# A change to a kernel

A Trainium2 kernel in Tile. Each change is traced through the code before it is run; then its result is given, and at the end why.

## The inputs

From the reference program:

~~~python
kernel_name = 'mk_decoder_preln_d2_seqx_r8_2d64e8'
~~~

The reference program's inputs, by name, type and shape:

~~~text
x: float32 [32, 64, 128]
ctx_512: float32 [32, 64, 64]
itok_BxS2xS_0_7: int32 [32, 64, 64]
L0_attn_wq: float32 [128, 128]
L0_attn_bq: float32 [128]
L0_attn_wk: float32 [128, 128]
L0_attn_bk: float32 [128]
L0_attn_wv: float32 [128, 128]
L0_attn_bv: float32 [128]
L0_attn_wo: float32 [128, 128]
L0_attn_bo: float32 [128]
L0_xattn_Wq: float32 [128, 1024]
L0_xattn_Wk: float32 [64, 1024]
L0_xattn_Wv: float32 [64, 1024]
L0_xattn_Wo: float32 [1024, 128]
L0_xattn_bo: float32 [128]
L0_ffn_W1: float32 [128, 32]
L0_ffn_b1: float32 [32]
L0_ffn_W2: float32 [32, 8]
L0_ffn_b2: float32 [8]
L0_ffn_Wa: float32 [8, 128, 512]
L0_ffn_Wb: float32 [8, 512, 128]
L1_attn_Wq: float32 [128, 128]
L1_attn_Wk: float32 [128, 128]
L1_attn_Wv: float32 [128, 128]
L1_attn_Wo: float32 [128, 128]
L1_attn_norm_w: float32 [16]
L1_xattn_proj_in: float32 [8, 256, 128]
L1_xattn_proj_out: float32 [8, 128, 256]
L1_ffn_Wr: float32 [128, 16]
L1_ffn_br: float32 [16]
L1_ffn_W1: float32 [16, 128, 512]
L1_ffn_W3: float32 [16, 128, 512]
L1_ffn_W2: float32 [16, 512, 128]
L1_ffn_gamma: float32 [16, 128]
L1_ffn_beta: float32 [16, 128]
~~~

## The kernel

This version passes the check below. Parts that the changes do not touch are left out, as marked.

~~~python
from contextlib import ExitStack
import concourse.bass as bass
import concourse.tile as tile
from concourse import mybir
from concourse.masks import make_identity
from concourse._compat import with_exitstack
F32 = mybir.dt.float32
I32 = mybir.dt.int32
U32 = mybir.dt.uint32
AF = mybir.ActivationFunctionType
ALU = mybir.AluOpType
AX = mybir.AxisListType
PSUM = bass.MemoryType.PSUM
P = 128
D = 128
B, S = 32, 64
T = B * S
NG = 4
GT = 4
NT = NG * GT
GN = GT * P
EPS = 1e-5
@with_exitstack
def decoder_kernel(ctx: ExitStack, tc: tile.TileContext, a: dict, out: bass.AP):
    nc = tc.nc
    V, A, G, PE = nc.vector, nc.scalar, nc.gpsimd, nc.tensor
    const = ctx.enter_context(tc.tile_pool(name="const", bufs=1))
    small = ctx.enter_context(tc.tile_pool(name="small", bufs=3))
    act = ctx.enter_context(tc.tile_pool(name="act", bufs=2))
    ps1 = ctx.enter_context(tc.tile_pool(name="ps1", bufs=4, space=PSUM))
    ps2 = ctx.enter_context(tc.tile_pool(name="ps2", bufs=2, space=PSUM))
    def bank():
        return ps1.tile([P, 512], F32, tag="b1", name="b1")
    def bank2():
        return ps2.tile([P, 1024], F32, tag="b2", name="b2")
    def v3(ap, n):
        return ap.rearrange("p (a b) -> p a b", a=n)
    def load(name, shape, src, eng=None):
        t = const.tile(shape, F32, tag=name, name=name)
        (eng or nc.sync).dma_start(t, src)
        return t
    def column(name):
        ap = a[name]
        return load(name, [ap.shape[0], 1], ap.unsqueeze(1))
    def bcast(name, eng=None):
        ap = a[name]
        return load(name, [P, ap.shape[0]], ap.partition_broadcast(P), eng)
    x = []
    for g in range(NG):
        xg = const.tile([P, GT, D], F32, tag=f"x{g}", name=f"x{g}")
# ... lines 51 to 71 left out
    gate_w = load(
        "gate_w", [P, NT, 64], a["ctx_sk"].rearrange("(t p) k -> p t k", p=P)
    )
    gate_i = const.tile([P, NT, 64], I32, tag="gate_i", name="gate_i")
# ... lines 76 to 79 left out
    ident = const.tile([P, P], F32, tag="ident", name="ident")
    make_identity(nc, ident)
    nhalf = const.tile([P, 32], F32, tag="nhalf", name="nhalf")
    G.memset(nhalf, -0.5)
    def keep(ap, pattern, base, mult, op=ALU.is_ge):
        G.affine_select(
            out=ap, in_=ap, compare_op=op, fill=0.0, base=base,
            pattern=pattern, channel_multiplier=mult,
        )
    def block_mask(name, nblk, width, size):
        m = const.tile([P, nblk, width], F32, tag=name, name=name)
        G.memset(m, 1.0)
        keep(m, [[-size, nblk], [0, width]], 0, 1)
        keep(m, [[size, nblk], [0, width]], size - 1, -1)
        return m
# ... lines 95 to 97 left out
    causal = const.tile([P, P], F32, tag="causal", name="causal")
# ... lines 99 to 101 left out
    def before(n):
        m = const.tile([P, n, n], F32, tag=f"before{n}", name=f"before{n}")
        G.memset(m, 1.0)
        keep(m, [[1, n], [-1, n]], 0, 0, ALU.is_gt)
        return m
    before8 = before(8)
    def rsqrt(dst, src, n, scale=1.0):
        G.tensor_scalar(dst, src, scale, EPS, ALU.mult, ALU.add)
        G.tensor_tensor(dst, dst, nhalf[:, :n], ALU.pow)
    def moments(src):
        st = small.tile([P, GT, 6], F32, tag="st", name="st")
        mv = small.tile([P, GT, 2], F32, tag="mv", name="mv")
        for t in range(GT):
            V.bn_stats(st[:, t, :], src[:, t, :])
        for t in range(GT):
            V.bn_aggr(mv[:, t, :], st[:, t, :])
        rs = small.tile([P, GT], F32, tag="rs", name="rs")
        rsqrt(rs, mv[:, :, 1], GT)
        return mv, rs
    def normalised(g):
        mv, rs = moments(x[g])
        xn = act.tile([P, GT, D], F32, tag="xn", name="xn")
        for t in range(GT):
            V.tensor_scalar(
                xn[:, t, :], x[g][:, t, :], mv[:, t, 0:1], rs[:, t : t + 1],
                ALU.subtract, ALU.mult,
            )
        return xn
    def turned(xn, xT=None):
        pt = bank()
        for t in range(GT):
            PE.transpose(pt[:, t * P : (t + 1) * P], xn[:, t, :], ident)
        if xT is None:
            xT = act.tile([P, GN], F32, tag="xT", name="xT", bufs=3)
        A.copy(xT, pt)
        return xT
    def layernorm(g):
        xn = normalised(g)
        return xn, turned(xn)
    background = []
    def advance():
        while background:
            if next(background[0], StopIteration) is StopIteration:
                background.pop(0)
            else:
                return
    def over_tiles(ap, n=GT):
        return ap.unsqueeze(1).to_broadcast([P, n, ap.shape[1]])
    def add_to_x(g, psum):
        V.tensor_tensor(x[g], v3(psum, GT), x[g], ALU.add)
    def softmax_numerator(lg, n, e):
        mx = small.tile([P, n], F32, tag=f"mx{e}", name="mx")
        V.tensor_reduce(mx, lg, AX.X, ALU.max)
        V.tensor_tensor(
            lg, lg, mx.unsqueeze(2).to_broadcast([P, n, e]), ALU.subtract
        )
        A.activation(lg, lg, AF.Exp)
    def top_weights(w, p, n, e, k, below):
# ... lines 160 to 162 left out
        rank = act.tile(shape, F32, tag="rank", name="rank", bufs=1)
        eq = act.tile(shape, F32, tag="eq", name="eq", bufs=1)
        V.tensor_tensor(rank, other, own, ALU.is_gt)
        V.tensor_tensor(eq, other, own, ALU.is_equal)
        V.tensor_tensor(eq, eq, below.unsqueeze(1).to_broadcast(shape), ALU.mult)
        V.tensor_tensor(rank, rank, eq, ALU.add)
        rk = small.tile([P, n, e], F32, tag=f"rk{e}", name="rk")
        V.tensor_reduce(rk, rank, AX.X, ALU.add)
        V.scalar_tensor_tensor(w, rk, k - 0.5, p, ALU.is_lt, ALU.mult)
        tot = small.tile([P, n], F32, tag=f"tot{e}", name="tot")
# ... lines 173 to 176 left out
    def l0_attn():
        with tc.tile_pool(name="la", bufs=2) as la:
            def fm(dst, e, r):
                V.scalar_tensor_tensor(dst, e, 1.0, r, ALU.min, ALU.add)
            def project(g):
                _, xT = layernorm(g)
                G.tensor_tensor(x[g], x[g], over_tiles(l0_bo), ALU.add)
                pq = bank()
                PE.matmul(pq, l0_wq, xT, start=True, stop=True)
                pkv = bank2()
                for t in range(GT):
                    PE.matmul(
                        pkv[:, t * 256 : (t + 1) * 256],
                        xT[:, t * P : (t + 1) * P], l0_wkv, start=True, stop=True,
                    )
                kvb = la.tile([P, GT, 256], F32, tag="kvb", name="kvb")
                V.tensor_tensor(kvb, v3(pkv, GT), over_tiles(l0_bkv), ALU.add)
                qe = la.tile([P, GN], F32, tag="qe", name="qe")
                A.activation(qe, pq, AF.Exp, bias=l0_bq)
                qr = la.tile([P, GN], F32, tag="qr", name="qr")
                A.activation(qr, pq, AF.Relu, bias=l0_bq)
                ke = la.tile([P, GT, D], F32, tag="ke", name="ke")
                A.activation(ke, kvb[:, :, 0:D], AF.Exp)
                kr = la.tile([P, GT, D], F32, tag="kr", name="kr")
                G.tensor_scalar(kr, kvb[:, :, 0:D], 0.0, None, ALU.max)
                va = la.tile([P, GT, D + 1], F32, tag="va0", name="va0")
                G.memset(va[:, :, D : D + 1], 1.0)
                A.copy(va[:, :, 0:D], kvb[:, :, D : 2 * D])
                kf = la.tile([P, GT, D], F32, tag="kf", name="kf")
                fm(kf, ke, kr)
                qf = la.tile([P, GN], F32, tag="qf", name="qf")
                fm(qf, qe, qr)
                return qf, kf, va
            def summed(qf, kf, va):
                kvm = []
                for j in range(2):
# ... lines 213 to 219 left out
                    m = la.tile([P, GT, D + 16], F32, tag=f"kvm{j}", name=f"kvm{j}")
# ... lines 221 to 229 left out
            def attend(g, qf, kvm):
# ... lines 231 to 238 left out
                z = la.tile([P, GT, 16], F32, tag="z", name="z")
                V.tensor_scalar(z, po[:, :, D : D + 16], 1e-6, None, ALU.add)
                V.reciprocal(z, z)
                o = la.tile([P, GT, 16, 8], F32, tag="o0", name="o0")
# ... lines 243 to 248 left out
            def project_out(g, o):
# ... lines 250 to 255 left out
                oT = la.tile([P, GN], F32, tag="oT", name="oT")
# ... lines 257 to 277 left out
    def x0_load(pool):
# ... lines 279 to 283 left out
        ):
            raw0[name] = pool.tile(shape, F32, tag=f"x0_{name}", name=f"x0_{name}")
# ... lines 286 to 291 left out
    def x0_products():
        with tc.tile_pool(name="xp", bufs=1) as xp:
            x0_wq, x0_wk, x0_wv, x0_wo = (raw0[n] for n in ("wq", "wk", "wv", "wo"))
            wqT = xp.tile([P, 8, D], F32, tag="wqT", name="wqT")
            wkT = xp.tile([P, 8, 64], F32, tag="wkT", name="wkT")
            wvT = xp.tile([P, 8, 64], F32, tag="wvT", name="wvT")
# ... lines 298 to 329 left out
    def x0_context(n):
        for h in range(2 * n, 2 * n + 2):
            pt = bank()
            for i in range(4):
                PE.transpose(pt[:, i * P : (i + 1) * P], ctx_km[:, 4 * h + i, :], ident)
            (A.copy if h % 2 else V.tensor_copy)(ctx_mk[:, 4 * h : 4 * h + 4, :], v3(pt, 4))
    def l0_xattn():
        with tc.tile_pool(name="xa", bufs=2) as xa:
            def project(g):
                _, xT = layernorm(g)
                G.tensor_tensor(x[g], x[g], over_tiles(x0_bo), ALU.add)
                qT = xa.tile([P, 8, GN], F32, tag="qT", name="qT")
                for c in range(8):
                    pq = bank()
                    PE.matmul(
                        pq, x0_a[:, c].rearrange("p r k -> p (r k)"), xT, start=True, stop=True
                    )
                    (V.tensor_copy if c % 4 == 3 else A.copy)(qT[:, c, :], pq)
                return qT
            def scores(i, qT):
# ... lines 350 to 359 left out
                mx = small.tile([P, 16], F32, tag="smx", name="smx")
                V.tensor_reduce(mx, ps3, AX.X, ALU.max)
                e = xa.tile([P, 16, 64], F32, tag="e", name="e", bufs=4)
# ... lines 363 to 366 left out
                sm = small.tile([P, 16], F32, tag="ssm", name="ssm")
# ... lines 368 to 373 left out
            def values(i, pr):
                pT = xa.tile([P, 8, P], F32, tag="pT", name="pT")
                uT = xa.tile([P, 8, P], F32, tag="uT", name="uT")
# ... lines 377 to 381 left out
                for j in range(2):
# ... lines 383 to 385 left out
                    if j:
                        V.tensor_copy(uT[:, :, n], pu)
                    else:
                        A.copy(uT[:, :, n], pu)
                py = bank()
# ... lines 391 to 394 left out
            qTs, held = {0: project(0)}, {}
            for i in range(NT + 2):
                if i < NT:
                    if i % GT == 1 and i // GT + 1 < NG:
                        qTs[i // GT + 1] = project(i // GT + 1)
# ... lines 400 to 406 left out
    def down(h, w, nf):
        py = v3(bank(), GT)
        for t in range(GT):
            for c in range(nf):
                PE.matmul(
                    py[:, t, :], h[:, c, t * P : (t + 1) * P], w[:, c, :],
                    start=c == 0, stop=c == nf - 1,
                )
        return py
    def weighted_add(g, py, w, e):
        for t in range(GT):
            xt = x[g][:, t, :]
            i = g * GT + t
            V.scalar_tensor_tensor(
                xt, py[:, t, :], w[:, i, e : e + 1], xt, ALU.mult, ALU.add
            )
    gate = const.tile([P, NT, 8], F32, tag="gate", name="gate")
    RB = B // 2
    ZB = 3
    ZN = (3 * RB - 8) // ZB + 8
    ZS = ZN * ZB
    ET = mybir.EngineType
    IN_RANGE = "made on the chip from sums of zeros and ones"
    zp_pool = tc.tile_pool(name="zp", bufs=2)
    zp = zp_pool.__enter__()
    zx, zacc, ztab, zidx, zzone = [], [], [], [], []
    for r in range(2):
        for lst, shape, dt, name in (
            (zx, [P, (RB + 1) * S], F32, "zx"), (zacc, [P, (RB + 1) * S], F32, "zacc"),
            (ztab, [P, ZS], F32, "ztab"), (zidx, [1, ZS], I32, "zidx"),
            (zzone, [1, ZN], I32, "zzone"),
        ):
            lst.append(zp.tile(shape, dt, tag=f"{name}{r}", name=f"{name}{r}", bufs=1))
    in_zone = zp.tile([P, P], F32, tag="in_zone", name="in_zone", bufs=1)
    ahead = zp.tile([P, P], F32, tag="ahead", name="ahead", bufs=1)
    zones_before = zp.tile([P, P], F32, tag="zones_before", name="zones_before", bufs=1)
    places = zp.tile([P, ZS], F32, tag="places", name="places", bufs=1)
    zsteps = zp.tile([P, 6], F32, tag="zsteps", name="zsteps", bufs=1)
    of_pair = zp.tile([P, 2], F32, tag="of_pair", name="of_pair", bufs=1)
    pooled = zp.tile([P, B], F32, tag="pooled", name="pooled", bufs=1)
    xw_pool = tc.tile_pool(name="xw", bufs=1)
    xw = xw_pool.__enter__()
    x0_a = xw.tile([P, 8, 2, 64], F32, tag="x0_a", name="x0_a")
    x0_m = xw.tile([P, 8, D], F32, tag="x0_m", name="x0_m")
    ctx_km = xw.tile([P, B, P], F32, tag="ctx_km", name="ctx_km")
    ctx_mk = xw.tile([P, B, P], F32, tag="ctx_mk", name="ctx_mk")
    zone_routed = set()
    def zone_constants():
        exact = dict(allow_small_or_imprecise_dtypes=True)
        blocks16 = [[-16, 8], [0, 16]]
        G.memset(in_zone, 1.0)
# ... lines 458 to 460 left out
        G.tensor_copy(ahead, in_zone)
        keep(ahead, [[1, P]], 0, -1, ALU.is_gt)
        G.memset(zones_before, ZB / 16.0)
        keep(zones_before.rearrange("p (z b) -> p z b", z=8), [[16, 8], [0, 16]], -1, -1)
        G.iota(places, pattern=[[1, ZS]], base=0, channel_multiplier=0, **exact)
        G.iota(zsteps, pattern=[[ZB, 6]], base=0, channel_multiplier=0, **exact)
        z8 = zp.tile([P, 8], F32, tag="z8", name="z8", bufs=1)
        G.iota(z8, pattern=[[1, 8]], base=0, channel_multiplier=0, **exact)
        V.tensor_tensor(z8, z8, hm8.rearrange("p e o -> p (e o)"), ALU.mult)
        V.tensor_reduce(of_pair[:, 1:2], z8, AX.X, ALU.add)
        G.iota(of_pair[:, 0:1], pattern=[[0, 1]], base=-RB, channel_multiplier=1, **exact)
        V.scalar_tensor_tensor(
            of_pair[:, 0:1], of_pair[:, 1:2], -16.0, of_pair[:, 0:1], ALU.mult, ALU.add
# ... lines 474 to 477 left out
    def zone_in(g):
        r, c = divmod(g, 2)
        xn = normalised(g)
        yield
        xT = turned(xn, zx[r][:, c * GN : (c + 1) * GN])
        G.tensor_tensor(x[g], x[g], xn, ALU.add)
        V.tensor_reduce(pooled[:, 8 * g : 8 * g + 8], v3(xT, 8), AX.X, ALU.add)
        if c == 1:
            yield from zone_route(r)
    def zone_route(r):
# ... lines 488 to 492 left out
        h = small.tile([32, RB], F32, tag="rh", name="rh")
        A.activation(h, ph[0:32, 0:RB], AF.Tanh, bias=f0_b1, scale=1.0 / S)
        hr = zp.tile([32, 8, RB], F32, tag="rhr", name="rhr")
# ... lines 496 to 499 left out
        lg = zp.tile([P, 1, 8], F32, tag="lg8", name="lg8")
        V.tensor_tensor(lg[:, 0, :], pl[:, 0:8], f0_b2, ALU.add)
        softmax_numerator(lg, 1, 8)
        w8 = zp.tile([P, 1, 8], F32, tag="w8", name="w8")
        rk = top_weights(w8, lg, 1, 8, 3, before8)
        own = hm8.rearrange("p e o -> p (e o)")
        t8 = zp.tile([P, 2, 8], F32, tag="t8", name="t8")
        V.scalar_tensor_tensor(t8[:, 0, :], rk[:, 0, :], 2.5, own, ALU.is_lt, ALU.mult)
        V.tensor_tensor(t8[:, 1, :], w8[:, 0, :], own, ALU.mult)
        sw = zp.tile([P, 2], F32, tag="sw", name="sw")
        V.tensor_reduce(sw, t8, AX.X, ALU.add)
        wrep = zp.tile([P, P], F32, tag="wrep", name="wrep")
# ... lines 512 to 515 left out
        n = zp.tile([P, 1], F32, tag="zn", name="zn")
        V.tensor_copy(n, pn[:, 0:1])
        over = zp.tile([P, 6], F32, tag="zover", name="zover")
        V.tensor_scalar(over, zsteps, n, None, ALU.is_lt)
        nb = zp.tile([P, 1], F32, tag="znb", name="znb")
        V.tensor_reduce(nb, over, AX.X, ALU.add)
# ... lines 522 to 525 left out
        slot = zp.tile([P, 1], F32, tag="zslot", name="zslot")
        V.tensor_copy(slot, pslot[:, 0:1])
        at = zp.tile([P, ZS], F32, tag="zat", name="zat")
# ... lines 529 to 533 left out
        V.tensor_copy(zzone[r], pt[0:1, 128 : 128 + ZS].rearrange("p (k b) -> p k b", b=ZB)[:, :, 0])
        V.tensor_scalar(zidx[r], pt[0:1, 0:ZS], float(RB), None, ALU.add)
        pw = bank()
        PE.matmul(pw[:, 0:ZS], wrep, at, start=True, stop=True)
        V.tensor_copy(ztab[r], pw[:, 0:ZS])
        zone_routed.add(r)
    def l0_ffn():
        with tc.tile_pool(name="f0", bufs=2) as f0:
            gi = f0.tile([P, NT * 64], F32, tag="gi", name="gi", bufs=1)
            G.tensor_copy(gi, gate_i.rearrange("p t k -> p (t k)"))
            def gate_of(e):
                m = f0.tile([P, NT, 64], F32, tag="gm", name="gm")
                V.scalar_tensor_tensor(
                    m.rearrange("p t k -> p (t k)"), gi, float(e),
                    gate_w.rearrange("p t k -> p (t k)"), ALU.is_equal, ALU.mult,
                )
                V.tensor_reduce(gate[:, :, e], m, AX.X, ALU.add)
            def load_weights(r, k):
                z = nc.sync.value_load(zzone[r][0:1, k : k + 1], min_val=0, max_val=7)
                wa = zp.tile([D, 512], F32, tag="wa", name="wa", bufs=3)
                nc.sync.dma_start(
                    wa, a["L0_ffn_Wa"][bass.ds(z, 1)].rearrange("o d f -> (o d) f")
                )
                wb = zp.tile([P, 4, D], F32, tag="wb", name="wb", bufs=3)
                nc.sync.dma_start(
                    wb, a["L0_ffn_Wb"][bass.ds(z, 1)].rearrange("o (c p) d -> p (o c) d", p=P)
                )
                return wa, wb
            def columns(r, k, engine):
                _, v = nc.values_load_multi_w_load_instructions(
                    zidx[r][0:1, ZB * k : ZB * k + ZB], engines=[engine], min_val=0,
                    max_val=RB, skip_runtime_bounds_check_because=IN_RANGE,
                )
                return [bass.ds(i * S, S) for i in v]
            def first(r, k, wa, wb):
                xb = zp.tile([P, ZB, S], F32, tag="xb", name="xb", bufs=3)
                for i, c in enumerate(columns(r, k, ET.Pool)):
                    G.tensor_copy(xb[:, i, :], zx[r][:, c])
                ph = v3(bank2(), 4)
                for c in range(4):
                    PE.matmul(
                        ph[:, c, 0 : ZB * S], wa[:, c * P : (c + 1) * P],
                        xb.rearrange("p i n -> p (i n)"), start=True, stop=True,
                    )
                h = zp.tile([P, 4, ZB * S], F32, tag="zh", name="zh")
                A.activation(h, ph[:, :, 0 : ZB * S], AF.Gelu_apprx_tanh)
                return h
            def second(r, k, h, wa, wb):
                py = bank()[:, 0 : ZB * S]
                for c in range(4):
                    PE.matmul(py, wb[:, c, :], h[:, c, :], start=c == 0, stop=c == 3)
                for i, c in enumerate(columns(r, k, ET.DVE)):
                    to = zacc[r][:, c]
                    p = ZB * k + i
                    V.scalar_tensor_tensor(
                        to, py[:, i * S : (i + 1) * S], ztab[r][:, p : p + 1], to,
                        ALU.mult, ALU.add,
                    )
            def add_round(r):
                for g in range(2 * r, 2 * r + 2):
                    pt = bank()
                    for t in range(GT):
                        c = ((g % 2) * GT + t) * P
                        PE.transpose(pt[:, t * P : (t + 1) * P], zacc[r][:, c : c + P], ident)
                    add_to_x(g, pt)
            while 0 not in zone_routed:
                advance()
            work = [(r, k) for r in range(2) for k in range(ZN)]
            loaded = {i: load_weights(*work[i]) for i in range(2)}
            held = None
            for i, (r, k) in enumerate(work):
                if i + 2 < len(work):
                    while work[i + 2][0] not in zone_routed:
                        advance()
                    loaded[i + 2] = load_weights(*work[i + 2])
                w = loaded.pop(i)
                h = first(r, k, *w)
                if held is not None:
                    second(*held)
                    if held[1] == ZN - 1:
# ... lines 614 to 620 left out
    def l1_attn(following):
        with tc.tile_pool(name="lc", bufs=2) as lc:
            wo_n = lc.tile([D, D], F32, tag="wo_n", name="wo_n", bufs=1)
            V.tensor_scalar(wo_n, l1_woT, l1_nw, None, ALU.mult)
            def project(g):
                _, xT = layernorm(g)
                pq, pk, pv = bank(), bank(), bank()
                PE.matmul(pq, l1_wqT, xT, start=True, stop=True)
                PE.matmul(pk, l1_wkT, xT, start=True, stop=True)
                for t in range(GT):
                    c = slice(t * P, (t + 1) * P)
                    PE.matmul(pv[:, c], xT[:, c], l1_wvT, start=True, stop=True)
                qT = lc.tile([P, GN], F32, tag="qT3", name="qT3")
                A.copy(qT, pq)
                kT = lc.tile([P, GN], F32, tag="kT3", name="kT3")
                A.copy(kT, pk)
                va = lc.tile([P, GT, 8, 17], F32, tag="va", name="va")
# ... lines 638 to 641 left out
            def spread(t, qT):
                c = slice(t * P, (t + 1) * P)
                qx = lc.tile([P, 8, P], F32, tag="qx", name="qx")
                (G if t % 2 else V).tensor_tensor(
                    qx, over_tiles(qT[:, c], 8), hm8.to_broadcast([P, 8, P]), ALU.mult
                )
                return qx
            def score(t, qx, kT):
                c = slice(t * P, (t + 1) * P)
                ps = bank2()
                for h in range(2):
                    PE.matmul(
                        ps[:, h * 512 : (h + 1) * 512], kT[:, c],
                        qx[:, 4 * h : 4 * h + 4, :].rearrange("p h n -> p (h n)"),
                        start=True, stop=True,
                    )
                sT = lc.tile([P, 8, P], F32, tag="sT", name="sT")
                V.tensor_tensor(sT, v3(ps, 8), over_tiles(causal, 8), ALU.mult)
                return sT
            def attend(t, sT, va, on):
                po = v3(bank()[:, 0 : 8 * 17], 8)
                for h in range(8):
                    PE.matmul(po[:, h, :], sT[:, h, :], va[:, t, h, :], start=True, stop=True)
                dn = small.tile([P, 8], F32, tag="dn", name="dn")
                V.tensor_scalar(dn, po[:, :, 16], -1.0, 1.0, ALU.mult, ALU.max)
                V.tensor_tensor(dn, po[:, :, 16], dn, ALU.max)
                V.reciprocal(dn, dn)
                V.tensor_tensor(
                    on[:, t], po[:, :, 0:16], dn.unsqueeze(2).to_broadcast([P, 8, 16]),
                    ALU.mult,
                )
            def rmsnorm(on):
                on3 = on.rearrange("p t h d -> p (t h) d")
                sq = lc.tile([P, 32, 16], F32, tag="sq", name="sq")
                G.tensor_tensor(sq, on3, on3, ALU.mult)
                ss = small.tile([P, 32], F32, tag="ss", name="ss")
                V.tensor_reduce(ss, sq, AX.X, ALU.add)
                rsqrt(ss, ss, 32, 1.0 / 16)
                G.tensor_tensor(on3, on3, ss.unsqueeze(2).to_broadcast([P, 32, 16]), ALU.mult)
            def project_out(g, on):
# ... lines 682 to 684 left out
                        pt[:, t * P : (t + 1) * P],
                        on[:, t].rearrange("p h d -> p (h d)"), ident,
                    )
                oT = lc.tile([P, GN], F32, tag="oT3", name="oT3")
                A.copy(oT, pt)
                py = bank()
                for t in range(GT):
                    c = slice(t * P, (t + 1) * P)
                    PE.matmul(py[:, c], oT[:, c], wo_n, start=True, stop=True)
                add_to_x(g, py)
            groups, spreads, scored = {}, {}, {}
            for i in range(NT + 5):
                g, t = divmod(i, GT)
                if i < NT:
                    if t == 0:
                        on = lc.tile([P, GT, 8, 16], F32, tag="on", name="on", bufs=3)
                        groups[g] = (*project(g), on)
                    spreads[i] = spread(t, groups[g][0])
                if 0 <= i - 1 < NT:
                    g, t = divmod(i - 1, GT)
                    scored[i - 1] = score(t, spreads.pop(i - 1), groups[g][1])
                if 0 <= i - 2 < NT:
                    g, t = divmod(i - 2, GT)
                    attend(t, scored.pop(i - 2), *groups[g][2:])
                    if t == GT - 1:
                        rmsnorm(groups[g][3])
                if i >= 8 and i % GT == 0:
                    project_out(i // GT - 2, groups[i // GT - 2][3])
                if i == 13 or 16 <= i < NT + 4:
                    next(following)
    def x1_load(x1):
        wi = x1.tile([D, 8, 256], F32, tag="wi", name="wi", bufs=1)
        wo = x1.tile([P, 8, 2, D], F32, tag="wo", name="wo", bufs=1)
        for e in range(8):
            nc.sync.dma_start(wi[:, e, :], a["pinT"][e])
            nc.sync.dma_start(wo[:, e], a["poutT"][e].rearrange("(c p) d -> p c d", p=P))
        return wi, wo
    def l1_xattn(x1, wi, wo, finished):
        xTs = {}
        def first(e, g):
            h = x1.tile([P, 2, GN], F32, tag="h", name="h")
            for c in range(2):
                ph = bank()
                PE.matmul(
                    ph, wi[:, e, c * P : (c + 1) * P], xTs[g], start=True, stop=True
                )
                A.activation(h[:, c, :], ph, AF.Relu)
            return h
        def second(e, g, h):
            weighted_add(g, down(h, wo[:, e], 2), gate, e)
            if e == 7:
                background.append(finished(g))
        held = None
        xn = normalised(0)
        yield
        xTs[0] = turned(xn)
        for g in range(NG):
            for e in range(8):
                if e == (4 if g == 0 else 0) and g + 1 < NG:
                    xn = normalised(g + 1)
                if e == (6 if g == 0 else 2) and g + 1 < NG:
                    xTs[g + 1] = turned(xn)
                h = first(e, g)
                if held is not None:
                    second(*held)
                advance()
                held = (e, g, h)
                yield
        second(*held)
        while background:
            advance()
    E5 = 16
    CAP = T
    NB = (2 * T - E5) // P + E5
    RW = D + 2
    SPARE = 2 * T
    dram = ctx.enter_context(
        tc.tile_pool(name="dram", bufs=1, space=bass.MemoryType.DRAM)
    )
    rows = dram.tile([E5 * CAP + NB * P, RW], F32, tag="rows", name="rows")
    ybuf = dram.tile([2 * T + NB * P, D], F32, tag="ybuf", name="ybuf")
    sync_data = mybir.DependencyInfo(
        mybir.DependencyClass.Sync, mybir.DependencyReason.DATA
    )
    def raw(i):
        return getattr(i, "ins", i)
    def behind(i, others):
        for o in others:
            tc.add_manual_dep(raw(i), raw(o).name, sync_data, reason="reads its rows")
    def apart(i, key):
        tc.declare_no_dep(raw(i), group=key, reason="distinct rows")
        tc.add_to_no_dep_group(key, raw(i))
    w16 = const.tile([P, NT, E5], F32, tag="w16", name="w16")
    given = const.tile([P, E5], F32, tag="given", name="given")
    empty = const.tile([P, RW], F32, tag="empty", name="empty")
    iota16 = const.tile([P, E5], F32, tag="iota16", name="iota16")
    dest = const.tile([P, NT, 2], F32, tag="dest", name="dest")
    before_p = const.tile([P, P], F32, tag="before_p", name="before_p")
    ones_p = const.tile([P, P], F32, tag="ones_p", name="ones_p")
    steps = const.tile([P, E5], F32, tag="steps", name="steps")
    blocks = const.tile([1, NB], F32, tag="blocks", name="blocks")
    filled, scattered = [], []
    def l1_ffn_constants():
        G.memset(empty, 0.0)
        G.iota(
            empty[:, D : D + 1], pattern=[[0, 1]], base=SPARE, channel_multiplier=1,
            allow_small_or_imprecise_dtypes=True,
        )
        exact = dict(allow_small_or_imprecise_dtypes=True)
        G.iota(iota16, pattern=[[1, E5]], base=0, channel_multiplier=0, **exact)
        G.iota(given, pattern=[[CAP, E5]], base=0, channel_multiplier=0, **exact)
        G.iota(steps, pattern=[[P, E5]], base=0, channel_multiplier=0, **exact)
        G.iota(blocks, pattern=[[1, NB]], base=0, channel_multiplier=0, **exact)
        G.iota(dest, pattern=[[P, NT], [T, 2]], base=0, channel_multiplier=1, **exact)
        G.memset(ones_p, 1.0)
        G.memset(before_p, 1.0)
        keep(before_p, [[1, P]], 0, -1, ALU.is_gt)
        n = rows.shape[0] // P
        for j in range(0, n, 64):
            m = min(64, n - j)
            filled.append(
                nc.sync.dma_start(
                    rows[j * P : (j + m) * P, :].rearrange("(j p) d -> p j d", p=P),
                    empty.unsqueeze(1).to_broadcast([P, m, RW]),
                )
            )
    def route(g):
        xn = normalised(g)
        yield
        xT = turned(xn)
        yield
        pl = bank()
        for t in range(GT):
            PE.matmul(
                pl[:, 16 * t : 16 * t + 16], xT[:, t * P : (t + 1) * P], f1_wr,
                start=True, stop=True,
            )
        lg = f1.tile([P, GT, E5], F32, tag="lg16", name="lg16")
        V.tensor_tensor(lg, v3(pl[:, 0 : 16 * GT], GT), over_tiles(f1_br), ALU.add)
        softmax_numerator(lg, GT, E5)
        top = f1.tile([P, GT, 8], F32, tag="top", name="top")
        at = f1.tile([P, GT, 8], U32, tag="at", name="at")
        for t in range(GT):
            V.max(top[:, t, :], lg[:, t, :])
            V.max_index(at[:, t, :], top[:, t, :], lg[:, t, :])
        atf = f1.tile([P, GT, 2], F32, tag="atf", name="atf")
        V.tensor_copy(atf, at[:, :, 0:2])
        m = f1.tile([P, 2, GT, E5], F32, tag="m", name="m")
        for k in range(2):
            V.tensor_tensor(
                m[:, k], over_tiles(iota16),
                atf[:, :, k].unsqueeze(2).to_broadcast([P, GT, E5]), ALU.is_equal,
            )
        both = f1.tile([P, GT, E5], F32, tag="both", name="both")
        V.tensor_tensor(both, m[:, 0], m[:, 1], ALU.add)
        yield
        pp = bank()
        flat = both.rearrange("p t e -> p (t e)")
        PE.matmul(pp[:, 0:64], before_p, flat, start=True, stop=True)
        PE.matmul(pp[:, 64:128], ones_p, flat, start=True, stop=True)
        rank = f1.tile([P, GT, E5], F32, tag="rank16", name="rank16")
        for t in range(GT):
            V.tensor_tensor(rank[:, t, :], pp[:, 16 * t : 16 * t + 16], given, ALU.add)
            V.tensor_tensor(given, pp[:, 64 + 16 * t : 80 + 16 * t], given, ALU.add)
        slot = f1.tile([P, GT, 2], F32, tag="slot", name="slot")
        picked = f1.tile([P, 2, GT, E5], F32, tag="picked", name="picked")
        for k in range(2):
            V.tensor_tensor(picked[:, k], rank, m[:, k], ALU.mult)
            V.tensor_reduce(slot[:, :, k], picked[:, k], AX.X, ALU.add)
        sloti = f1.tile([P, GT, 2], I32, tag="sloti", name="sloti")
        V.tensor_copy(sloti, slot)
        tot = small.tile([P, GT], F32, tag="tot16", name="tot16")
        V.tensor_tensor(tot, top[:, :, 0], top[:, :, 1], ALU.add)
        V.reciprocal(tot, tot)
        xr = f1.tile([P, GT, 2, RW], F32, tag="xr", name="xr")
        tok = slice(g * GT, (g + 1) * GT)
        for k in range(2):
            A.copy(xr[:, :, k, 0:D], xn)
        V.tensor_copy(xr[:, :, :, D], dest[:, tok, :])
        V.tensor_tensor(
            xr[:, :, :, D + 1], top[:, :, 0:2], tot.unsqueeze(2).to_broadcast([P, GT, 2]),
            ALU.mult,
        )
        for t in range(GT):
            for k in range(2):
                i = G.indirect_dma_start(
                    out=rows, out_offset=bass.IndirectOffsetOnAxis(ap=sloti[:, t, k : k + 1], axis=0),
                    in_=xr[:, t, k, :], in_offset=None,
                )
                apart(i, "rows")
                behind(i, filled)
                scattered.append(i)
        wg = w16[:, tok, :]
        for k in range(2):
            V.tensor_tensor(
                m[:, k], m[:, k],
                xr[:, :, k, D + 1].unsqueeze(2).to_broadcast([P, GT, E5]), ALU.mult,
            )
        V.tensor_tensor(wg, m[:, 0], m[:, 1], ALU.add)
    def add_betas(g):
        wg = w16[:, g * GT : (g + 1) * GT, :]
        pw = bank()
        for t in range(GT):
            PE.transpose(pw[0:16, t * P : (t + 1) * P], wg[:, t, :], ident)
        wT = f1.tile([16, GN], F32, tag="wT", name="wT")
        A.copy(wT, pw[0:16, :])
        pb = bank()
        for t in range(GT):
            c = slice(t * P, (t + 1) * P)
            PE.matmul(pb[:, c], wT[:, c], f1_beta, start=True, stop=True)
        add_to_x(g, pb)
    def block_table():
        n = f1.tile([1, E5], F32, tag="n", name="n", bufs=1)
        V.scalar_tensor_tensor(n, iota16[0:1], float(-CAP), given[0:1], ALU.mult, ALU.add)
        over = f1.tile([1, E5, E5], F32, tag="over", name="over", bufs=1)
        V.tensor_tensor(
            over, n.unsqueeze(2).to_broadcast([1, E5, E5]),
            steps[0:1].unsqueeze(1).to_broadcast([1, E5, E5]), ALU.is_gt,
        )
        nb = f1.tile([1, E5], F32, tag="nb", name="nb", bufs=1)
        V.tensor_reduce(nb, over, AX.X, ALU.add)
        end = f1.tile([1, E5], F32, tag="end", name="end", bufs=1)
        V.tensor_tensor_scan(end, ones_p[0:1, 0:E5], nb, 0.0, ALU.mult, ALU.add)
        past = f1.tile([1, NB, E5], F32, tag="past", name="past", bufs=1)
        V.tensor_tensor(
            past, blocks.unsqueeze(2).to_broadcast([1, NB, E5]),
            end.unsqueeze(1).to_broadcast([1, NB, E5]), ALU.is_ge,
        )
        tab = f1.tile([1, 2, NB], F32, tag="tab", name="tab", bufs=1)
        V.tensor_reduce(tab[:, 0, :], past, AX.X, ALU.add)
        V.tensor_tensor(past, past, nb.unsqueeze(1).to_broadcast([1, NB, E5]), ALU.mult)
        start = f1.tile([1, NB], F32, tag="start", name="start", bufs=1)
        V.tensor_reduce(start, past, AX.X, ALU.add)
        V.tensor_tensor(start, blocks, start, ALU.subtract)
        V.scalar_tensor_tensor(
            tab[:, 1, :], tab[:, 0, :], float(CAP // P), start, ALU.mult, ALU.add
        )
        V.tensor_scalar(tab[:, 0, :], tab[:, 0, :], float(E5 - 1), None, ALU.min)
        tabi = f1.tile([1, 2, NB], I32, tag="tabi", name="tabi", bufs=1)
        V.tensor_copy(tabi, tab)
        return tabi
    def f2_load(f2):
        w2 = f2.tile([P, E5 * 512], F32, tag="w2", name="w2", bufs=1)
        for e in range(0, E5, 4):
            nc.sync.dma_start(
                w2[:, e * 512 : (e + 4) * 512].rearrange("p (e c d) -> p e c d", e=4, c=4),
                a["L1_ffn_W2"][e : e + 4].rearrange("e (c p) d -> p e c d", p=P),
            )
        gamma = f2.tile([P, E5 * D], F32, tag="gamma", name="gamma", bufs=1)
        nc.sync.dma_start(gamma, a["gamma_row"].partition_broadcast(P))
        return w2, gamma
    def l1_ffn(f2, w2, gamma):
        tabi = block_table()
        written = []
        def load_block(b):
            e = nc.sync.value_load(tabi[0:1, 0, b : b + 1], min_val=0, max_val=E5 - 1)
            r = nc.sync.value_load(
                tabi[0:1, 1, b : b + 1], min_val=0, max_val=rows.shape[0] // P - 1
            )
            xb = f2.tile([P, RW], F32, tag="xb", name="xb", bufs=7)
            behind(nc.sync.dma_start(xb, rows[bass.ds(r * P, P), :]), scattered)
            w1 = f2.tile([D, 512], F32, tag="w1", name="w1", bufs=4)
            nc.sync.dma_start(w1, a["L1_ffn_W1"][bass.ds(e, 1)].rearrange("o d f -> (o d) f"))
            w3 = f2.tile([D, 512], F32, tag="w3", name="w3", bufs=4)
            nc.sync.dma_start(w3, a["L1_ffn_W3"][bass.ds(e, 1)].rearrange("o d f -> (o d) f"))
            return xb, w1, w3
        def expert_of(b, engine):
            _, v = nc.values_load_multi_w_load_instructions(
                tabi[0:1, 0, b : b + 1], engines=[engine], min_val=0, max_val=E5 - 1,
                skip_runtime_bounds_check_because=IN_RANGE,
            )
            return v[0]
        def first(b, xb, w1, w3):
            pt = bank()
            PE.transpose(pt[:, 0:P], xb[:, 0:D], ident)
            xT = f2.tile([P, P], F32, tag="xTb", name="xTb")
            A.copy(xT, pt[:, 0:P])
            ph = bank2()
            for c in range(4):
                cols = slice(c * P, (c + 1) * P)
                PE.matmul(ph[:, cols], w1[:, cols], xT, start=True, stop=True)
            for c in range(4):
                cols = slice(c * P, (c + 1) * P)
                PE.matmul(
                    ph[:, 512 + c * P : 512 + (c + 1) * P], w3[:, cols], xT,
                    start=True, stop=True,
                )
            h = f2.tile([P, 512], F32, tag="h5", name="h5")
            A.activation(h, ph[:, 0:512], AF.Silu)
            V.tensor_tensor(h, ph[:, 512:1024], h, ALU.mult)
            return h
        def second(b, h, xb, w1, w3):
            py = bank()[:, 0:D]
            e = expert_of(b, ET.PE)
            for c in range(4):
                PE.matmul(
                    py, h[:, c * P : (c + 1) * P], w2[:, bass.ds(e * 512 + c * P, P)],
                    start=c == 0, stop=c == 3,
                )
            st = small.tile([P, 6], F32, tag="st5", name="st5")
            mv = small.tile([P, 2], F32, tag="mv5", name="mv5")
            V.bn_stats(st, py)
            V.bn_aggr(mv, st)
            rs = small.tile([P, 1], F32, tag="rs5", name="rs5")
            rsqrt(rs, mv[:, 1:2], 1)
            G.tensor_tensor(rs, rs, xb[:, D + 1 : D + 2], ALU.mult)
            y = f2.tile([P, D], F32, tag="y5", name="y5", bufs=6)
            e = expert_of(b, ET.DVE)
            V.scalar_tensor_tensor(
                y, py, mv[:, 0:1], gamma[:, bass.ds(e * D, D)], ALU.subtract, ALU.mult
            )
            V.tensor_scalar(y, y, rs, None, ALU.mult)
            to = small.tile([P, 1], F32, tag="to", name="to", bufs=6)
            V.tensor_scalar(
                to, xb[:, D : D + 1], SPARE - 0.5, float(b * P), ALU.is_gt, ALU.mult
            )
            toi = small.tile([P, 1], I32, tag="toi", name="toi", bufs=6)
            V.tensor_tensor(toi, to, xb[:, D : D + 1], ALU.add)
            i = G.indirect_dma_start(
                out=ybuf, out_offset=bass.IndirectOffsetOnAxis(ap=toi, axis=0), in_=y,
                in_offset=None,
            )
            apart(i, "ybuf")
            written.append(i)
        held = None
        loaded = {b: load_block(b) for b in range(3)}
        for b in range(NB):
            if b + 3 < NB:
                loaded[b + 3] = load_block(b + 3)
            now = loaded.pop(b)
            h = first(b, *now)
            if held is not None:
                second(*held)
            held = (b, h, *now)
            if b < NG:
                add_betas(b)
        second(*held)
        for g in range(NG):
            for k in range(2):
                y = f2.tile([P, GT, D], F32, tag=f"yk{k}", name=f"yk{k}")
                n = k * T + g * GN
                behind(
                    nc.sync.dma_start(
                        y, ybuf[n : n + GN, :].rearrange("(t p) d -> p t d", p=P)
                    ),
                    written,
                )
                V.tensor_tensor(x[g], x[g], y, ALU.add)
            nc.sync.dma_start(
                out[g * GN : (g + 1) * GN, :].rearrange("(t p) d -> p t d", p=P), x[g]
            )
    with tc.tile_pool(name="xraw", bufs=1) as xraw:
        x0_load(xraw)
        l1_ffn_constants()
        zone_constants()
        l0_attn()
    l0_xattn()
    xw_pool.__exit__(None, None, None)
    l0_ffn()
    zp_pool.__exit__(None, None, None)
    with (
        tc.tile_pool(name="f1", bufs=2) as f1,
        tc.tile_pool(name="f2", bufs=2) as f2,
    ):
        with tc.tile_pool(name="x1", bufs=2) as x1:
            following = l1_xattn(x1, *x1_load(x1), route)
            shared = f2_load(f2)
            l1_attn(following)
            for _ in following:
                pass
        l1_ffn(f2, *shared)
_RAW = [
    "L0_attn_wq", "L0_attn_bq", "L0_attn_wo", "L0_attn_bo",
    "L0_xattn_Wq", "L0_xattn_Wk", "L0_xattn_Wv", "L0_xattn_Wo", "L0_xattn_bo",
    "L0_ffn_W1", "L0_ffn_b1", "L0_ffn_W2", "L0_ffn_b2", "L0_ffn_Wa", "L0_ffn_Wb",
    "L1_ffn_Wr", "L1_ffn_br", "L1_ffn_W1", "L1_ffn_W3", "L1_ffn_W2", "L1_ffn_beta",
]
def kernel(**inputs):
    import numpy as np
    import concourse.bacc as bacc
    from concourse.bass_utils import run_bass_kernel_spmd
    i = {k: np.asarray(v) for k, v in inputs.items()}
    ctx_ = i["ctx_512"]
    arrays = {k: i[k] for k in _RAW}
    arrays.update(
        x=i["x"].reshape(T, D),
        wkv=np.concatenate([i["L0_attn_wk"], i["L0_attn_wv"]], axis=1),
        bkv=np.concatenate([i["L0_attn_bk"], i["L0_attn_bv"]]),
        ctxT=ctx_.transpose(2, 0, 1).reshape(64, T),
        ctx_sk=ctx_.transpose(0, 2, 1).reshape(T, 64),
        itok_sk=i["itok_BxS2xS_0_7"].transpose(0, 2, 1).reshape(T, 64),
        L1_wqT=i["L1_attn_Wq"].T,
        L1_wkT=i["L1_attn_Wk"].T,
        L1_wvT=i["L1_attn_Wv"].T,
        L1_woT=i["L1_attn_Wo"].T,
        L1_nw=np.tile(i["L1_attn_norm_w"], 8).reshape(D, 1),
        pinT=i["L1_xattn_proj_in"].transpose(0, 2, 1),
        poutT=i["L1_xattn_proj_out"].transpose(0, 2, 1),
        gamma_row=i["L1_ffn_gamma"].reshape(16 * D),
    )
    arrays = {f"in_{k}": np.ascontiguousarray(v) for k, v in arrays.items()}
    nc = bacc.Bacc("TRN2", target_bir_lowering=False, num_devices=1)
    aps = {
        k[3:]: nc.dram_tensor(k, v.shape, mybir.dt.from_np(v.dtype), kind="ExternalInput").ap()
        for k, v in arrays.items()
    }
    out = nc.dram_tensor("out_dram", (T, D), F32, kind="ExternalOutput").ap()
# ... lines 1092 to 1096 left out
~~~

## The check

Each version is built for the chip and then run in the instruction-level simulator with its race detector on. The run must end, and the outputs must be finite and agree with the reference within bounds. A version can fail by a data race, a semaphore race, a deadlock, NaN or inf, wrong values, a read of memory that it has not written, or a refusal by the build. The simulator fills memory that was never written with NaN and refuses most reads of bytes that still belong to an earlier tile. Tile gives a tile its slot at its first write; tiles of one tag take their slots in the order in which the code first writes them, while other ready work may be reordered; a deadlock over slots is found when the kernel is built.

## Change 1, to the kernel above

~~~diff
--- before.py
+++ after.py
@@ -757,7 +757,7 @@
     CAP = T
     NB = (2 * T - E5) // P + E5
     RW = D + 2
-    SPARE = 2 * T
+    NOWHERE = 1 << 20
     dram = ctx.enter_context(
         tc.tile_pool(name="dram", bufs=1, space=bass.MemoryType.DRAM)
     )
@@ -779,6 +779,7 @@
     empty = const.tile([P, RW], F32, tag="empty", name="empty")
     iota16 = const.tile([P, E5], F32, tag="iota16", name="iota16")
     dest = const.tile([P, NT, 2], F32, tag="dest", name="dest")
+    spare = const.tile([P, NB], F32, tag="spare", name="spare")
     before_p = const.tile([P, P], F32, tag="before_p", name="before_p")
     ones_p = const.tile([P, P], F32, tag="ones_p", name="ones_p")
     steps = const.tile([P, E5], F32, tag="steps", name="steps")
@@ -786,16 +787,14 @@
     filled, scattered = [], []
     def l1_ffn_constants():
         G.memset(empty, 0.0)
-        G.iota(
-            empty[:, D : D + 1], pattern=[[0, 1]], base=SPARE, channel_multiplier=1,
-            allow_small_or_imprecise_dtypes=True,
-        )
+        G.memset(empty[:, D : D + 1], float(NOWHERE))
         exact = dict(allow_small_or_imprecise_dtypes=True)
         G.iota(iota16, pattern=[[1, E5]], base=0, channel_multiplier=0, **exact)
         G.iota(given, pattern=[[CAP, E5]], base=0, channel_multiplier=0, **exact)
         G.iota(steps, pattern=[[P, E5]], base=0, channel_multiplier=0, **exact)
         G.iota(blocks, pattern=[[1, NB]], base=0, channel_multiplier=0, **exact)
         G.iota(dest, pattern=[[P, NT], [T, 2]], base=0, channel_multiplier=1, **exact)
+        G.iota(spare, pattern=[[P, NB]], base=2 * T, channel_multiplier=1, **exact)
         G.memset(ones_p, 1.0)
         G.memset(before_p, 1.0)
         keep(before_p, [[1, P]], 0, -1, ALU.is_gt)
@@ -954,11 +953,15 @@
                 skip_runtime_bounds_check_because=IN_RANGE,
             )
             return v[0]
-        def first(b, xb, w1, w3):
+        def turned_rows(b, xb, w1, w3):
+            to = xb[:, D : D + 1]
+            V.tensor_scalar(to.bitcast(I32), to, spare[:, b : b + 1], None, ALU.min)
             pt = bank()
             PE.transpose(pt[:, 0:P], xb[:, 0:D], ident)
             xT = f2.tile([P, P], F32, tag="xTb", name="xTb")
             A.copy(xT, pt[:, 0:P])
+            return xT
+        def first(b, xT, xb, w1, w3):
             ph = bank2()
             for c in range(4):
                 cols = slice(c * P, (c + 1) * P)
@@ -994,15 +997,10 @@
                 y, py, mv[:, 0:1], gamma[:, bass.ds(e * D, D)], ALU.subtract, ALU.mult
             )
             V.tensor_scalar(y, y, rs, None, ALU.mult)
-            to = small.tile([P, 1], F32, tag="to", name="to", bufs=6)
-            V.tensor_scalar(
-                to, xb[:, D : D + 1], SPARE - 0.5, float(b * P), ALU.is_gt, ALU.mult
-            )
-            toi = small.tile([P, 1], I32, tag="toi", name="toi", bufs=6)
-            V.tensor_tensor(toi, to, xb[:, D : D + 1], ALU.add)
             i = G.indirect_dma_start(
-                out=ybuf, out_offset=bass.IndirectOffsetOnAxis(ap=toi, axis=0), in_=y,
-                in_offset=None,
+                out=ybuf,
+                out_offset=bass.IndirectOffsetOnAxis(ap=xb[:, D : D + 1].bitcast(I32), axis=0),
+                in_=y, in_offset=None,
             )
             apart(i, "ybuf")
             written.append(i)
@@ -1012,7 +1010,10 @@
             if b + 3 < NB:
                 loaded[b + 3] = load_block(b + 3)
             now = loaded.pop(b)
-            h = first(b, *now)
+            xT = xT_next if b else turned_rows(b, *now)
+            if b + 1 < NB:
+                xT_next = turned_rows(b + 1, *loaded[b + 1])
+            h = first(b, xT, *now)
             if held is not None:
                 second(*held)
             held = (b, h, *now)
~~~

### Trace

1. The diff, hunk by hunk.
 - `SPARE = 2 * T` is removed and `NOWHERE = 1 << 20` is added.
 - A new const tile `spare`, `[P, NB]` F32, tag `spare`, one buffer.
 - The iota into `empty[:, D : D + 1]` becomes `G.memset(empty[:, D : D + 1], float(NOWHERE))`. A new iota writes `spare` with base `2 * T`, step P per column, 1 per partition.
 - `first` is split. `turned_rows` overwrites column D of `xb` with int32 and produces `xT` (tag `xTb`). `first` takes `xT` as an argument.
 - `second` loses the tiles `to` and `toi` (pool `small`, 6 buffers each). The scatter takes its offsets from `xb[:, D : D + 1].bitcast(I32)`.
 - The loop calls `turned_rows(b + 1, ...)` before `first(b, ...)`.

2. Names. `SPARE` was read in the iota, in `second`, and nowhere else that is printed; both uses are gone. `spare` is defined before `l1_ffn_constants` and `l1_ffn` use it, and `NB` precedes it. `turned_rows(b, xb, w1, w3)` receives `b, *now`, four arguments. `first(b, xT, xb, w1, w3)` receives `b, xT, *now`, five. `held = (b, h, *now)` still fits `second(b, h, xb, w1, w3)`. At b = 0 the expression `xT_next if b else turned_rows(b, *now)` does not evaluate `xT_next`. At b = 46 the guard `b + 1 < NB` is false, and `xT_next` from b = 45 was already taken.

3. Numbers. T = 2048, so NB = (4096 - 16) // 128 + 16 = 31 + 16 = 47. `spare[p, b]` = 4096 + 128b + p, ranging from 4096 to 4096 + 46·128 + 127 = 10111. `ybuf` has 4096 + 47·128 = 10112 rows, so the last index is in range. `dest` holds 128t + p + 2048k, at most 15·128 + 127 + 2048 = 4095. Hence min(dest, spare) = dest for a real row, since 4095 < 4096. An empty row holds 1048576, and its min is `spare`. The former code gave an empty row 4096 + p + 128b, the same number. All values lie below 2^24, where the Trainium skill's VectorE page says the fp32 arithmetic is exact for integers, so the int32 result is exact.

4. Is every row read by `load_block` filled with NOWHERE or overwritten by a scatter? `rows` has 16·2048 + 47·128 rows, n = 303 blocks, filled for j = 0, 64, 128, 192, 256 with m = 64, 64, 64, 64, 47. Blocks past the end have `tab[:, 0]` = 16 before the clamp, so r = 256 + (b - used), at most 302. Scatters still wait on the fills (`behind(i, filled)`), and loads on the scatters (`behind(..., scattered)`). The fills read `empty` after both memsets; the second memset rewrites a column of the first in the same tile, which Tile tracks, and each Pool core handles the same partitions in both. Column D + 1 stays 0. Covered.

5. Could two scatters hit one row of `ybuf` while `apart(i, "ybuf")` removes their ordering? For an empty row the destination depends on (b, p) uniquely. For a real row, each (token, k) pair has its own `dest`, and each slot appears in one block. Rows stay distinct, within one DMA and across the 47 of them.

6. The in-place write: `V.tensor_scalar(to.bitcast(I32), to, spare[:, b : b + 1], None, ALU.min)`. Input is fp32, output int32, one element of 4 bytes per partition at the same address, with one element read and then written. An fp32 pointer scalar with second scalar `None` is the form of `V.tensor_scalar(over, zsteps, n, None, ALU.is_lt)`, and an int32 output from fp32 input appears in `V.tensor_scalar(zidx[r], ...)`. The address is 128·4 bytes into the row, element aligned. All operands start at partition 0, so the two SBUF inputs share a quadrant. Overlap trouble in the 2-port mode concerns partially shifted operands; here they coincide and a single element leaves nothing to split.

7. Does anything read column D as fp32 after the overwrite? The transpose reads `xb[:, 0:D]`. `second` reads `xb[:, D + 1 : D + 2]` for the weight and column D only through the bitcast. `turned_rows` runs exactly once per b: b = 0 in trip 0, b + 1 in trip b, for b + 1 up to 46. No double conversion, so a second min over integer bits does not arise.

8. Order of the write and the offset read. The scatter on Pool reads column D written by VectorE; formerly it read `toi`, also written by VectorE. The access goes through the same tile, so Tile records the dependency and emits the wait. The new view changes only dtype, at equal size. The offset column now has a partition step of one `xb` row, rather than a tile of its own; `sloti[:, t, k : k + 1]` is likewise a column in a wider tile used as an offset. Whether the view carries the tile identity for tracking is settled by builder behaviour; nothing printed speaks against it.

9. Slots of `xb`, 7 buffers. Its life now extends to completion of the scatter in `second(b)`. Trip 0: blocks 0 to 2 are loaded before the loop, block 3 in trip 0. Block 7 is loaded in trip 4 and needs slot 0, whose last accessor is the scatter in `second(0)`, issued in trip 1. Generally `load_block(b + 3)` needs block b - 4, whose `second` came in trip b - 3, three trips earlier. Last load: block 46 in trip 43 needs block 39, finished in trip 40. No cycle from slots.

10. Slots of `xTb`, pool default 2. Trip 0 writes xT(0) and xT(1). Trip b writes xT(b + 1) into the slot of xT(b - 1), whose matmuls were in `first(b - 1)`, trip b - 1. Trip 1: xT(2) takes the slot of xT(0), read in trip 0. Trip 45: xT(46) takes that of xT(44). Two live at a time, exactly enough.

11. Queue order around the moved transposes. In code order PE meets transpose(b + 1) before `first(b)`, and that transpose waits for the load of `xb(b + 1)`, issued on sync in trip b - 2. In code order sync passes `w1(b)` and `w3(b)` before that load, and with 4 buffers these need `first(b - 4)`, earlier on PE. `xb(b + 1)` itself needs scatter b - 6. In the other direction, `w1(b + 3)` needs `first(b - 1)`, in the previous trip; PE's preceding transpose(b) needs only `xb(b)`, already ahead on sync. In code order VectorE likewise meets the min on `xb(b + 1)` before `second(b - 1)`, and that load depends on scatter b - 6, whose inputs VectorE made earlier. All edges point back.

12. PSUM. Tag `b1` has 4 slots. Trip 0 writes pt(0), pt(1), then the `add_betas(0)` banks pw and pb; trip 1 writes pt(2), then py(0), pw, pb. Each is released by a copy or by VectorE reads that follow in order. A bank is a whole 2 KiB tile, so the moved pt does not share a bank with py while both are live; `ph` is untouched in `ps2`.

13. Space. `spare` adds 47·4 = 188 bytes per partition to const; `small` loses twelve 4-byte buffers before padding. Net growth is at most about 140 bytes or negative with padding. The total cannot be formed because pool lines are left out.

14. Unused rows still give finite data: `xb` columns 0 to D - 1 are zeros, variance 0, `rsqrt` adds EPS, weight 0. Final reads of `ybuf` cover rows 0 to 4095 and wait on `written`, all 47 scatters.

15. Weighing. No fault emerged. The riskiest new access is the scatter's offset read of the in-place int32 column of `xb`; it is closed by the single `turned_rows` call per block and by the `bufs=7` arithmetic of step 9. The remaining doubt is builder handling of the bitcast view. The version is forecast to pass.

Verdict before the run: it passes the check (chance of passing: 87 in 100).

### Result

The version passed the check. It also gave the right result on a Trainium2 chip.

## Why change 1 passed

A near version failed with a data race:

~~~text
RaceCondition: Single-core race (core 0)
WRITE(ybuf_177) without proper synchronization with prior op WRITE(ybuf_177) that updates DMASW1_49 to 80, but this WRITE only waited on DMASW1_49 >= 64. Both are SDMA packets (numbered per (queue, engine) ring, over the whole run, in the order their producers registered them): prior is packet #33 on SWDGE queue 0 (qPoolDynamic) engine 14; current is packet #34 on SWDGE queue 0 (qPoolDynamic) engine 14: same ring (engine 14), but no packet from #33 up to (not including) #34 carries DMB or WB, and a bit on the later packet itself orders nothing before it. Remedy: DMB or WB on the earlier packet [cut]
[cut]
~~~

From that version to this one (the hunks that bear on the fault; one other is left out):

~~~diff
--- before.py
+++ after.py
@@ -758,10 +758,10 @@
     NB = (2 * T - E5) // P + E5
     RW = D + 2
-    SPARE = 2 * T
+    NOWHERE = 1 << 20
     dram = ctx.enter_context(
         tc.tile_pool(name="dram", bufs=1, space=bass.MemoryType.DRAM)
     )
     rows = dram.tile([E5 * CAP + NB * P, RW], F32, tag="rows", name="rows")
-    ybuf = dram.tile([2 * T + P, D], F32, tag="ybuf", name="ybuf")
+    ybuf = dram.tile([2 * T + NB * P, D], F32, tag="ybuf", name="ybuf")
     sync_data = mybir.DependencyInfo(
         mybir.DependencyClass.Sync, mybir.DependencyReason.DATA
@@ -779,5 +779,6 @@
     empty = const.tile([P, RW], F32, tag="empty", name="empty")
     iota16 = const.tile([P, E5], F32, tag="iota16", name="iota16")
-    dest = const.tile([P, NT, 2], I32, tag="dest", name="dest")
+    dest = const.tile([P, NT, 2], F32, tag="dest", name="dest")
+    spare = const.tile([P, NB], F32, tag="spare", name="spare")
     before_p = const.tile([P, P], F32, tag="before_p", name="before_p")
     ones_p = const.tile([P, P], F32, tag="ones_p", name="ones_p")
@@ -787,8 +788,5 @@
     def l1_ffn_constants():
         G.memset(empty, 0.0)
-        G.iota(
-            empty[:, D : D + 1].bitcast(I32), pattern=[[0, 1]], base=SPARE,
-            channel_multiplier=1,
-        )
+        G.memset(empty[:, D : D + 1], float(NOWHERE))
         exact = dict(allow_small_or_imprecise_dtypes=True)
         G.iota(iota16, pattern=[[1, E5]], base=0, channel_multiplier=0, **exact)
@@ -796,5 +794,6 @@
         G.iota(steps, pattern=[[P, E5]], base=0, channel_multiplier=0, **exact)
         G.iota(blocks, pattern=[[1, NB]], base=0, channel_multiplier=0, **exact)
-        G.iota(dest, pattern=[[P, NT], [T, 2]], base=0, channel_multiplier=1)
+        G.iota(dest, pattern=[[P, NT], [T, 2]], base=0, channel_multiplier=1, **exact)
+        G.iota(spare, pattern=[[P, NB]], base=2 * T, channel_multiplier=1, **exact)
         G.memset(ones_p, 1.0)
         G.memset(before_p, 1.0)
@@ -955,5 +954,7 @@
             )
             return v[0]
-        def turned_rows(xb, w1, w3):
+        def turned_rows(b, xb, w1, w3):
+            to = xb[:, D : D + 1]
+            V.tensor_scalar(to.bitcast(I32), to, spare[:, b : b + 1], None, ALU.min)
             pt = bank()
             PE.transpose(pt[:, 0:P], xb[:, 0:D], ident)
@@ -1010,7 +1011,7 @@
                 loaded[b + 3] = load_block(b + 3)
             now = loaded.pop(b)
-            xT = xT_next if b else turned_rows(*now)
+            xT = xT_next if b else turned_rows(b, *now)
             if b + 1 < NB:
-                xT_next = turned_rows(*loaded[b + 1])
+                xT_next = turned_rows(b + 1, *loaded[b + 1])
             h = first(b, xT, *now)
             if held is not None:
~~~

The easiest place to break is the scatter into `ybuf`. `apart(i, "ybuf")` declares "distinct rows" and so takes away the ordering between the scatters of different blocks; every row index must then really differ.

A real row keeps its `dest`, at most 4095. An empty row carries `float(NOWHERE)`, 1048576, and `V.tensor_scalar(to.bitcast(I32), to, spare[:, b : b + 1], None, ALU.min)` turns it into 4096 + 128b + p. This is unique per block and partition, at most 10111 of the 10112 rows in `[2 * T + NB * P, D]`. One `turned_rows` call per block makes the conversion once.

The near version lacked that per-block term. Its iota put `SPARE` + p into column D of every empty row, `ybuf` had only `2 * T + P` rows, and `turned_rows(xb, w1, w3)` did not know b. Empty rows at the same p in two blocks therefore went to one row. The message reports just such a WRITE against WRITE on `ybuf`, packets #33 and #34 on one ring, waiting for 64 where 80 was due. It names neither blocks nor rows, so the pair is likely two scatters with empty rows.

The rule that same-ring writes are unordered when no packet from the earlier up to the later carries DMB or WB comes from the message; the DMA page of the Trainium skill agrees that a later write may finish before an earlier one. Before the change, `float(b * P)` in `second` gave the same separation.

The trace in hindsight. The forecast was right. Steps 3 and 5 decided it: unique spare rows from 4096 to 10111, hence no overlap under `apart`.

Step 11 is overstated: "transpose(b) needs only `xb(b)`". It also writes `pt = bank()`, so it needs a `b1` slot. In steady state the owner four tiles back is pt(b - 2), released by `A.copy(xT, pt[:, 0:P])`, so no cycle follows. The other recounted numbers hold: 47 blocks, 303 row blocks, 7 `xb` slots, 188 bytes.

Step 8 left open whether the bitcast offset view keeps its tracking. The pass shows that the race detector found no fault there in this run, and the chip run gave the right result. Step 13 could not form the space total; the build accepted it.

To carry over. When a change alters the row indices of scatters whose mutual ordering has been declared away, check that padding rows, as well as real rows, get a different destination in every block and that the destination buffer holds them all.
